# A change to a kernel

A Trainium2 kernel in Tile for eight cores. Each change is traced through the code before it is run; then its result is given, and at the end why.

## The inputs

From the reference program:

~~~python
kernel_name = 'mk_recurrent_d1_jaxref_r2_9564ea'
_drawn_inputs = setup_float32
def setup_float32(seed: int=0):
    np.random.seed(seed)
    _w = jnp.asarray
    def _L0_attn_setup():
        import jax, jax.numpy as jnp
        import numpy as np
        D_MODEL = 1024
        N_HEADS = 16
        HEAD_DIM = D_MODEL // N_HEADS
        SCALE = HEAD_DIM ** (-0.5)
        key = jax.random.key(0)
        ks = jax.random.split(key, 9)
        B, L, D = (4, 2048, D_MODEL)
        s = 1.0 / np.sqrt(D)
        inp = {'x': jax.random.normal(ks[0], (B, L, D), dtype=jnp.float32)}
        inp['Wq'] = jax.random.normal(ks[1], (D, D), dtype=jnp.float32) * s
        inp['bq'] = jnp.zeros((D,), dtype=jnp.float32)
        inp['Wk'] = jax.random.normal(ks[2], (D, D), dtype=jnp.float32) * s
        inp['bk'] = jnp.zeros((D,), dtype=jnp.float32)
        inp['Wv'] = jax.random.normal(ks[3], (D, D), dtype=jnp.float32) * s
        inp['bv'] = jnp.zeros((D,), dtype=jnp.float32)
        inp['Wo'] = jax.random.normal(ks[4], (D, D), dtype=jnp.float32) * s
        inp['bo'] = jnp.zeros((D,), dtype=jnp.float32)
        return inp
    _L0_attn_in = _L0_attn_setup()
    def _L0_ffn_setup():
        import jax, jax.numpy as jnp
        import numpy as np
        E = 8
        K = 2
        CAP = 256
        H = 1024
        F = 4096
        key = jax.random.key(0)
        ks = jax.random.split(key, 6)
        inp = {'hidden_states': jax.random.normal(ks[0], (2, 512, H), jnp.float32), 'router_w': jax.random.normal(ks[1], (E, H), jnp.float32) * (0.01 / np.sqrt(H)), 'w1': jax.random.normal(ks[2], (F, H), jnp.float32) * (1.0 / np.sqrt(H)), 'b1': jax.random.normal(ks[3], (F,), jnp.float32) * 0.01, 'w2': jax.random.normal(ks[4], (H, F), jnp.float32) * (1.0 / np.sqrt(F)), 'b2': jax.random.normal(ks[5], (H,), jnp.float32) * 0.01}
        return inp
    _L0_ffn_in = _L0_ffn_setup()
    _d = {'L0_attn_x': _L0_attn_in['x'], 'L0_attn_Wq': _L0_attn_in['Wq'], 'L0_attn_bq': _L0_attn_in['bq'], 'L0_attn_Wk': _L0_attn_in['Wk'], 'L0_attn_bk': _L0_attn_in['bk'], 'L0_attn_Wv': _L0_attn_in['Wv'], 'L0_attn_bv': _L0_attn_in['bv'], 'L0_attn_Wo': _L0_attn_in['Wo'], 'L0_attn_bo': _L0_attn_in['bo'], 'L0_ffn_router_w': _L0_ffn_in['router_w'], 'L0_ffn_w1': _L0_ffn_in['w1'], 'L0_ffn_b1': _L0_ffn_in['b1'], 'L0_ffn_w2': _L0_ffn_in['w2'], 'L0_ffn_b2': _L0_ffn_in['b2']}
    _x0 = _d['L0_attn_x']
    _d['L0_attn_x'] = jax.random.normal(jax.random.fold_in(jax.random.key(0), 1), (4, 1024, 1024), dtype=_x0.dtype)
    del _x0
    return _d
def setup_float32(seed=0):
    import zlib
    import numpy as np
    out = dict(_drawn_inputs(seed))
    spreads = {'L0_attn_bq': (0.0, 0.432),
     'L0_attn_bk': (0.0, 0.333),
     'L0_attn_bv': (0.0, 0.1),
     'L0_attn_bo': (0.0, 2.0)}
    factors = {'L0_ffn_b1': 8.0, 'L0_ffn_b2': 8.0}
    for name, (base, spread) in spreads.items():
        noise = np.random.default_rng([zlib.crc32(name.encode()), seed]).standard_normal(out[name].shape)
        drawn = base * np.exp(spread * noise) if base else spread * noise
        out[name] = jnp.asarray(drawn.astype(out[name].dtype))
    for name, factor in factors.items():
        out[name] = (out[name] * factor).astype(out[name].dtype)
    return out
def setup_inputs():
    return {k: jnp.asarray(v).astype(jnp.bfloat16) for k, v in setup_float32(0).items()}
~~~

## The kernel

This version passes the check below.

~~~python
import contextlib
import concourse.bass as bass
from concourse import mybir
from concourse.masks import make_identity, make_upper_triangular
ACT = mybir.ActivationFunctionType
ALU = mybir.AluOpType
AX = mybir.AxisListType
BF = mybir.dt.bfloat16
F32 = mybir.dt.float32
U32 = mybir.dt.uint32
I32 = mybir.dt.int32
ALL8 = ("core_a", "core_b", "hbm")
LOW4 = ("core_b", "hbm")
GROUPS = [list(range(8))]
NB = 4
D = 1024
CAP = 256.0
NT = 32
NU = 8
NG = 2
H = 512
W = 256
def input_shard_spec():
    return {
        "L0_attn_Wq": (ALL8, None),
        "L0_attn_Wk": (ALL8, None),
        "L0_attn_Wv": (ALL8, None),
        "L0_attn_Wo": (LOW4, None),
        "L0_attn_bq": (ALL8,),
        "L0_attn_bk": (ALL8,),
        "L0_attn_bv": (ALL8,),
        "L0_attn_bo": (LOW4,),
        "L0_ffn_w1": (ALL8, None),
        "L0_ffn_b1": (ALL8,),
        "L0_ffn_w2": (None, ALL8),
        "L0_ffn_b2": (LOW4,),
    }
def kernel(tc, ins, outs):
    nc = tc.nc
    out = outs[0]
    x = ins["L0_attn_x"]
    xrows = x[:, :, :].rearrange("b l d -> (b l) d")
    xquar = x[:, :, :].rearrange("b l (c d) -> (b l c) d", d=W)
    orows = out[:, :, :].rearrange("b l d -> (b l) d")
    pid_s = nc.sync.partition_id()
    kvd = nc.dram_tensor("kvd", [NB * D, 128], BF)
    TT = nc.vector.tensor_tensor
    TS = nc.vector.tensor_scalar
    STT = nc.vector.scalar_tensor_tensor
    COPY = nc.vector.tensor_copy
    MM = nc.tensor.matmul
    def after(inst, dep):
        tc.add_manual_dep(inst.ins, dep.ins.name, mybir.DependencyInfo(
            mybir.DependencyClass.Sync, mybir.DependencyReason.DATA), reason="pace")
        return inst
    with (
        tc.sbuf_pool(name="const", bufs=1) as cp,
        tc.sbuf_pool(name="big", bufs=1) as bp,
        tc.sbuf_pool(name="work", bufs=2) as wp,
        tc.psum_pool(name="ps", bufs=2) as pp,
        contextlib.ExitStack() as early,
        contextlib.ExitStack() as late,
        tc.manual_schedule(engines={mybir.EngineType.PE, mybir.EngineType.DVE,
                                    mybir.EngineType.Activation, mybir.EngineType.Pool}),
    ):
        ep = early.enter_context(tc.sbuf_pool(name="early", bufs=1))
        pid_v = nc.vector.partition_id()
        rwn = ep.tile([8, D], BF, name="rwn")
        nc.scalar.dma_start(out=rwn[:], in_=ins["L0_ffn_router_w"][:, :])
        wnat = {n: ep.tile([128, D], BF, name="n_" + n) for n in ("Wk", "Wv", "Wq")}
        xs = ep.tile([128, NB, D], BF, name="xs")
        for h in range(2):
            nc.sync.dma_start(out=xs[:, 0, h * 512:(h + 1) * 512],
                              in_=x[0, bass.ds(pid_s * 128, 128), h * 512:(h + 1) * 512])
        for b in range(1, NB):
            nc.sync.dma_start(out=xs[:, b, :], in_=x[b, bass.ds(pid_s * 128, 128), :])
        nc.sync.dma_start(out=wnat["Wk"][:], in_=ins["L0_attn_Wk"][:, :])
        nc.sync.dma_start(out=wnat["Wv"][:], in_=ins["L0_attn_Wv"][:, :])
        bias_b = cp.tile([128, 7], BF, name="bias_b")
        for i, n in enumerate(("bq", "bk", "bv")):
            nc.sync.dma_start(out=bias_b[:, i:i + 1], in_=ins["L0_attn_" + n][:].rearrange("(p o) -> p o", o=1))
        nc.sync.dma_start(
            out=bias_b[:, 3:7], in_=ins["L0_ffn_b1"][:].rearrange("(t p) -> p t", p=128),
            allow_slow_non_contiguous=True)
        w1n = ep.tile([128, 4, D], BF, name="w1n")
        w2n = ep.tile([128, 8, 512], BF, name="w2n")
        won = ep.tile([128, 2, D], BF, name="won")
        bob = cp.tile([128, W], BF, name="bob")
        b2b = cp.tile([128, W], BF, name="b2b")
        ident = cp.tile([128, 128], BF, name="ident")
        make_identity(nc, ident[:])
        ones = cp.tile([128, 128], BF, name="ones")
        nc.vector.memset(ones[:], 1.0)
        triu = ep.tile([128, 128], BF, name="triu")
        make_upper_triangular(nc, triu[:])
        trim = ep.tile([128, 128], BF, name="trim")
        nc.gpsimd.tensor_tensor(out=trim[:], in0=triu[:], in1=ones[:], op=ALU.subtract)
        iota = ep.tile([128, 128], BF, name="iota")
        nc.gpsimd.iota(iota[:], [[1, 128]], base=0, channel_multiplier=0, allow_small_or_imprecise_dtypes=True)
        iota8 = cp.tile([128, 8], F32, name="iota8")
        nc.gpsimd.iota(iota8[:], [[1, 8]], base=0, channel_multiplier=0, allow_small_or_imprecise_dtypes=True)
        iotp = cp.tile([128, 1], F32, name="iotp")
        nc.gpsimd.iota(iotp[:], [[0, 1]], base=0, channel_multiplier=1, allow_small_or_imprecise_dtypes=True)
        iott = ep.tile([128, NT], F32, name="iott")
        nc.gpsimd.iota(iott[:], [[1, NT]], base=0, channel_multiplier=0, allow_small_or_imprecise_dtypes=True)
        iotL = ep.tile([128, 4, 16], BF, name="iotL")
        nc.gpsimd.iota(iotL[:], [[0, 4], [1, 16]], base=1, channel_multiplier=0, allow_small_or_imprecise_dtypes=True)
        iotc = cp.tile([128, 4], F32, name="iotc")
        nc.gpsimd.iota(iotc[:], [[1, 4]], base=0, channel_multiplier=0, allow_small_or_imprecise_dtypes=True)
        mhalf = cp.tile([128, 1], F32, name="mhalf")
        nc.vector.memset(mhalf[:], -0.5)
        onesf = cp.tile([128, H], BF, name="onesf")
        nc.vector.memset(onesf[:], 1.0)
        segm = ep.tile([128, 16, NT], BF, name="segm")
        nc.gpsimd.memset(segm[:], 1.0)
        nc.gpsimd.memset(segm[:, :, 0:1], 0.0)
        def blocks(ap, n=8):
            return [ap[:, k * 128:(k + 1) * 128] for k in range(n)]
        def evac(dst, src, eng):
            if eng == "A":
                return nc.scalar.copy(dst, src)
            if eng == "V":
                return COPY(out=dst, in_=src)
            n = dst.shape[1] // 2
            nc.scalar.copy(dst[:, :n], src[:, :n])
            return COPY(out=dst[:, n:], in_=src[:, n:])
        def transposed(srcs):
            ps = pp.tile([128, 8, 128], BF, name="tps", bufs=2)
            for j, s in enumerate(srcs):
                nc.tensor.transpose(ps[:, j, :], s, ident[:])
            return ps
        def transpose8(dst, srcs, eng):
            return evac(dst, transposed(srcs)[:], eng)
        fillers = []
        def fill(n=1):
            for _ in range(min(n, len(fillers))):
                fillers.pop(0)()
        def ln_part(xt, h, st6=None):
            if st6 is None:
                st6 = wp.tile([128, 2, 6], F32, name="st6")
            nc.vector.bn_stats(out=st6[:, h, :], in_=xt[:, h * 512:(h + 1) * 512])
            return st6
        def ln_stats(xt, stat, rstd, st6=None):
            if st6 is None:
                st6 = ln_part(xt, 0)
            ln_part(xt, 1, st6)
            nc.vector.bn_aggr(out=stat, in_=st6[:])
            TS(out=rstd, in0=stat[:, 1:2], scalar1=1e-5, scalar2=None, op0=ALU.add)
        def ln_rstd(rstd):
            nc.gpsimd.tensor_tensor(out=rstd, in0=rstd, in1=mhalf[:], op=ALU.pow)
        def ln_apply(xt, stat, rstd):
            xn = wp.tile([128, D], BF, name="xn")
            TS(out=xn[:], in0=xt, scalar1=stat[:, 0:1], scalar2=rstd, op0=ALU.subtract, op1=ALU.mult)
            return xn
        block = []
        def meet(stream, dsts):
            leave()
            es = contextlib.ExitStack()
            cc = es.enter_context(tc.collective(
                replica_groups=GROUPS, shared_outs=dsts, shared_ins=[], sems=len(dsts), stream=stream))
            block[:] = [es, cc, iter(cc.sems)]
        def leave():
            if block:
                block[0].close()
                block.clear()
        def exchange(dst, src, **kw):
            cc, recv = block[1], next(block[2])
            inc = cc.remote_dma_broadcast_einops(dst, src, remote_sem=recv, **kw)
            return cc.wait_inc(recv, inc, acquire=[dst], acquire_for_writing=[])
        wT = {}
        def make_wT(n, eng):
            wT[n] = cp.tile([128, 8, 128], BF, name="T_" + n)
            return transpose8(wT[n][:], blocks(wnat[n]), eng)
        stat = ep.tile([128, NB, 2], F32, name="stat")
        rstd = ep.tile([128, NB], F32, name="rstd")
        lps = pp.tile([128, NB + 1, 8], F32, name="sm", bufs=1)
        rT = {}
        xnb = {}
        xT = {}
        def raw_T(b, eng):
            rT[b] = ep.tile([128, 8, 128], BF, name="rT", bufs=2)
            transpose8(rT[b][:], blocks(xs[:, b, :]), eng)
        def logits(b):
            for k in range(8):
                MM(lps[:, b, :], lhsT=rT[b][:, k, :], rhs=rwT[:, k, :], start=(k == 0), stop=(k == 7))
        def normalize(b):
            xnb[b] = ln_apply(xs[:, b, :], stat[:, b, :], rstd[:, b:b + 1])
        def xn_T(xn, eng):
            xo = wp.tile([128, 8, 128], BF, name="xo", bufs=4)
            return xo, transpose8(xo[:], blocks(xn), eng)
        def send_x(b, xo):
            if b == 3:
                xT[b] = x_tile("xT3")
                meet("x3", [xT[b][:]])
            exchange(xT[b][:], xo[:], repeat="R p k t -> S p R k t")
        def own_stats(b, st6=None):
            ln_stats(xs[:, b, :], stat[:, b, :], rstd[:, b:b + 1], st6)
        def x_tile(name):
            return bp.tile([128, 8, 8, 128], BF, name=name, tag="xT", bufs=4)
        gT = {}
        xT[0], xT[1], gT[0], xT[2] = [x_tile(n) for n in ("xT0", "xT1", "gT0", "xT2")]
        pall = ep.tile([128, 8, NB, 4], F32, name="pall")
        sla = ep.tile([128, 8, 112], BF, name="sla")
        meet("head", [t[:] for t in (xT[0], pall, xT[1], sla, gT[0], xT[2])])
        own_stats(0)
        ln_rstd(rstd[:, 0:1])
        part = ln_part(xs[:, 1, :], 0)
        rwT = ep.tile([128, 8, 8], BF, name="rwT")
        rps = pp.tile([128, 8, 8], BF, name="tps", bufs=2)
        for k in range(8):
            nc.tensor.transpose(rps[:, k, :], rwn[:, k * 128:(k + 1) * 128], ident[:8, :8])
        nc.scalar.copy(rwT[:], rps[:])
        raw_T(0, "A")
        for k in range(8):
            MM(lps[:, NB, :], lhsT=ones[:], rhs=rwT[:, k, :], start=(k == 0), stop=(k == 7))
        raw_T(1, "A")
        normalize(0)
        own_stats(1, part)
        xo, _ = xn_T(xnb[0], "V")
        send_x(0, xo)
        logits(0)
        ln_rstd(rstd[:, 1:2])
        own_stats(2)
        raw_T(2, "A")
        logits(1)
        ln_rstd(rstd[:, 2:3])
        own_stats(3)
        raw_T(3, "A")
        logits(2)
        ln_rstd(rstd[:, 3:4])
        normalize(1)
        logits(3)
        lraw = ep.tile([128, NB + 1, 8], F32, name="lraw")
        COPY(out=lraw[:], in_=lps[:])
        lg = ep.tile([128, NB, 8], F32, name="lg")
        top = ep.tile([128, NB, 8], F32, name="top")
        idx = ep.tile([128, NB, 8], U32, name="idx")
        pay = ep.tile([128, NB, 4], F32, name="pay")
        ex4 = ep.tile([128, NB, 8], F32, name="ex4")
        se = ep.tile([128, NB], F32, name="se")
        TT(out=lg[:], in0=lraw[:, NB:NB + 1, :].to_broadcast([128, NB, 8]),
           in1=stat[:, :, 0:1].to_broadcast([128, NB, 8]), op=ALU.mult)
        TT(out=lg[:], in0=lraw[:, 0:NB, :], in1=lg[:], op=ALU.subtract)
        TT(out=lg[:], in0=lg[:], in1=rstd[:].unsqueeze(2).to_broadcast([128, NB, 8]), op=ALU.mult)
        for b in range(NB):
            nc.vector.max(out=top[:, b, :], in_=lg[:, b, :])
        TT(out=ex4[:], in0=top[:], in1=top[:, :, 0:1].to_broadcast([128, NB, 8]), op=ALU.subtract)
        nc.scalar.activation(ex4[:], ex4[:], ACT.Exp)
        xo, _ = xn_T(xnb[1], "A")
        make_wT("Wk", "A")
        make_wT("Wv", "A")
        for b in range(NB):
            nc.vector.max_index(out=idx[:, b, :], in_max=top[:, b, :], in_values=lg[:, b, :])
        COPY(out=pay[:, :, 0:2], in_=idx[:, :, 0:2])
        nc.vector.tensor_reduce(out=se[:], in_=ex4[:], axis=AX.X, op=ALU.add)
        nc.vector.reciprocal(out=se[:], in_=se[:])
        TT(out=pay[:, :, 2:4], in0=ex4[:, :, 0:2], in1=se[:].unsqueeze(2).to_broadcast([128, NB, 2]), op=ALU.mult)
        exchange(pall[:], pay[:], repeat="R p b v -> S p R b v")
        def mine(ap):
            return ap.rearrange("p (b r) -> p b r", r=8)[:, :, bass.ds(pid_v, 1)]
        vals = ep.tile([128, NB, 7], BF, name="vals")
        COPY(out=vals[:, :, 0:1], in_=iotp[:].unsqueeze(1).to_broadcast([128, NB, 1]))
        TS(out=vals[:, :, 1:2], in0=mine(iott[:]), scalar1=1.0, scalar2=None, op0=ALU.add)
        COPY(out=vals[:, :, 3:4], in_=stat[:, :, 0:1])
        COPY(out=vals[:, :, 5:6], in_=rstd[:].unsqueeze(2))
        TT(out=vals[:, :, 4:5], in0=stat[:, :, 0:1], in1=vals[:, :, 3:4], op=ALU.subtract)
        TT(out=vals[:, :, 6:7], in0=rstd[:].unsqueeze(2), in1=vals[:, :, 5:6], op=ALU.subtract)
        send_x(1, xo)
        bias = cp.tile([128, 7], F32, name="bias")
        COPY(out=bias[:], in_=bias_b[:])
        carry = cp.tile([128, NB], F32, name="carry")
        phk = {}
        kvs = {}
        def proj(w, xt, half, at=8, between=None):
            ps = pp.tile([128, 512], F32, name="mm", bufs=3)
            for k in range(8):
                if k == at:
                    between()
                MM(ps[:], lhsT=wT[w][:, k, :], rhs=xt[:, half * 4:half * 4 + 4, k, :],
                   start=(k == 0), stop=(k == 7))
            return ps
        def phi_act(ps, col):
            ex = wp.tile([128, 512], BF, name="phe")
            nc.scalar.activation(ex[:], ps[:], ACT.Exp, bias=bias[:, col:col + 1])
            re = wp.tile([128, 512], BF, name="phr")
            act = nc.scalar.activation(re[:], ps[:], ACT.Relu, bias=bias[:, col:col + 1])
            return ex, re, act
        def phi_sum(ex, re, tag="ph"):
            ph = wp.tile([128, 512], BF, name=tag)
            STT(out=ph[:], in0=ex[:], scalar=1.0, in1=re[:], op0=ALU.min, op1=ALU.add)
            return ph
        psk = {}
        def k_proj(b, half, *inner):
            psk[b, half] = phi_act(proj("Wk", xT[b], half, *inner), 1)
            return psk[b, half][2]
        def k_phi(b, half):
            phk[b, half] = phi_sum(*psk[b, half][:2])
        def k_half(b, half):
            k_proj(b, half)
            k_phi(b, half)
        def v_half(b, half):
            v_proj(b, half)
            v_sum(b, half)
        psv = {}
        def v_proj(b, half, *inner):
            psv[b, half] = proj("Wv", xT[b], half, *inner)
        def v_sum(b, half, between=None):
            kv = ep.tile([128, H], F32, name="kv", bufs=2)
            STT(out=kv[:], in0=psv[b, half][:], scalar=bias[:, 2:3], in1=phk[b, half][:], op0=ALU.add, op1=ALU.mult,
                accum_out=carry[:, b:b + 1] if half == 0 else None)
            kvs[b, half] = ep.tile([128, H], BF, name="kvs", bufs=2)
            if between:
                between()
            nc.vector.tensor_tensor_scan(
                out=kvs[b, half][:], data0=onesf[:], data1=kv[:],
                initial=(0.0 if half == 0 else carry[:, b:b + 1]), op0=ALU.mult, op1=ALU.add)
        def kv_store(b, half):
            ps = pp.tile([128, 4, 128], BF, name="kps", bufs=1)
            for j in range(4):
                nc.tensor.transpose(ps[:, j, :], kvs[b, half][:, j * 128:(j + 1) * 128], ident[:])
            kvt = ep.tile([128, 4, 128], BF, name="kvt", bufs=2)
            nc.scalar.copy(kvt[:], ps[:])
            r0 = b * D + half * H
            nc.sync.dma_start(out=kvd[r0:r0 + H, :].rearrange("(j p) c -> p j c", p=128), in_=kvt[:])
        pe = ep.tile([128, 4, NT], F32, name="pe")
        COPY(out=pe[:].rearrange("p v (b r) -> p v b r", r=8), in_=pall[:].rearrange("p r b v -> p v b r"))
        oh = ep.tile([128, 16, NT], BF, name="oh")
        for j in range(2):
            TT(out=oh[:, j * 8:(j + 1) * 8, :], in0=iota8[:].unsqueeze(2).to_broadcast([128, 8, NT]),
               in1=pe[:, j, :].unsqueeze(1).to_broadcast([128, 8, NT]), op=ALU.is_equal)
        run = ep.tile([128, 16, NT], BF, name="run")
        nc.vector.tensor_tensor_scan(
            out=run[:].rearrange("p a t -> p (a t)"), data0=segm[:].rearrange("p a t -> p (a t)"),
            data1=oh[:].rearrange("p a t -> p (a t)"), initial=0.0, op0=ALU.mult, op1=ALU.add)
        pos = pp.tile([128, 16, NT], F32, name="sm", bufs=1)
        def positions():
            MM(pos[:], lhsT=trim[:], rhs=oh[:], start=True, stop=False)
            MM(pos[:], lhsT=ones[:], rhs=run[:], start=False, stop=False)
            MM(pos[:, 8:16, :], lhsT=ones[:], rhs=run[:, 0:8, NT - 1:NT].to_broadcast([128, 8, NT]),
               start=False, stop=True)
        ev1 = k_proj(0, 0, 6, positions)
        for ft in range(4):
            after(nc.sync.dma_start(out=w1n[:, ft, :], in_=ins["L0_ffn_w1"][ft * 128:(ft + 1) * 128, :]), ev1)
        kp = ep.tile([128, 16, NT], BF, name="kp")
        STT(out=kp[:], in0=pos[:], scalar=CAP, in1=oh[:], op0=ALU.is_le, op1=ALU.mult)
        kj = ep.tile([128, 2, NT], F32, name="kj")
        nc.vector.tensor_reduce(
            out=kj[:], in_=kp[:].rearrange("p (j e) t -> p j t e", j=2), axis=AX.X, op=ALU.add)
        kept = ep.tile([128, NT], BF, name="kept")
        TT(out=kept[:], in0=kj[:, 0, :], in1=kj[:, 1, :], op=ALU.max)
        krun = ep.tile([128, NT], BF, name="krun")
        nc.vector.tensor_tensor_scan(
            out=krun[:], data0=onesf[:, :NT], data1=kept[:], initial=0.0, op0=ALU.mult, op1=ALU.add)
        pj = ep.tile([128, 2, NT], F32, name="pj")
        TT(out=pj[:], in0=kj[:], in1=pe[:, 2:4, :], op=ALU.mult)
        TT(out=vals[:, :, 2:3], in0=mine(pj[:, 0, :]), in1=mine(pj[:, 1, :]), op=ALU.add)
        pk = pp.tile([128, 2, NT], F32, name="sm", bufs=1)
        def slots():
            MM(pk[:, 0, :], lhsT=trim[:], rhs=kept[:], start=True, stop=False)
            MM(pk[:, 0, :], lhsT=ones[:], rhs=krun[:], start=False, stop=True)
            MM(pk[:, 1, :], lhsT=ones[:], rhs=kept[:], start=True, stop=True)
        v_proj(0, 0, 6, slots)
        si = ep.tile([128, 3, NT], I32, name="si")
        STT(out=si[:, 0, :], in0=pk[:, 0, :], scalar=127.0, in1=kept[:], op0=ALU.add, op1=ALU.mult)
        TS(out=si[:, 1, :], in0=si[:, 0, :], scalar1=127, scalar2=None, op0=ALU.bitwise_and)
        TS(out=si[:, 2, :], in0=si[:, 0, :], scalar1=7, scalar2=None, op0=ALU.arith_shift_right)
        hif = ep.tile([128, NB, 1], F32, name="hif")
        COPY(out=hif[:], in_=mine(si[:, 1, :]))
        lof = ep.tile([128, NB, 1], F32, name="lof")
        COPY(out=lof[:], in_=mine(si[:, 2, :]))
        ohl = ep.tile([128, NB, 16], BF, name="ohl")
        TT(out=ohl[:], in0=iotL[:], in1=lof[:].to_broadcast([128, NB, 16]), op=ALU.is_equal)
        rhsB = ep.tile([128, NB, 7, 16], BF, name="rhsB")
        TT(out=rhsB[:], in0=ohl[:].unsqueeze(2).to_broadcast([128, NB, 7, 16]),
           in1=vals[:].unsqueeze(3).to_broadcast([128, NB, 7, 16]), op=ALU.mult)
        ohh = ep.tile([128, NB, 128], BF, name="ohh")
        for b in range(NB):
            eng = nc.gpsimd if b < 2 else nc.vector
            eng.tensor_scalar(out=ohh[:, b, :], in0=iota[:], scalar1=hif[:, b, 0:1], scalar2=None, op0=ALU.is_equal)
        fl = ep.tile([128, 2, NT], F32, name="fl")
        STT(out=fl[:, 0, :], in0=pk[:, 1, :], scalar=0.0, in1=iott[:], op0=ALU.is_gt, op1=ALU.mult)
        TS(out=fl[:, 1, :], in0=pk[:, 1, :], scalar1=128.0, scalar2=64.0, op0=ALU.is_ge, op1=ALU.mult)
        k_proj(0, 1)
        pl = pp.tile([128, 112], F32, name="sm", bufs=1)
        for b in range(NB):
            MM(pl[:], lhsT=ohh[:, b, :], rhs=rhsB[:, b, :, :].rearrange("p v s -> p (v s)"), start=(b == 0), stop=(b == NB - 1))
        slo = ep.tile([128, 112], BF, name="slo")
        ev = COPY(out=slo[:], in_=pl[:])
        after(nc.sync.dma_start(out=wnat["Wq"][:], in_=ins["L0_attn_Wq"][:, :]), ev)
        for i in range(4):
            after(nc.sync.dma_start(out=w2n[:, 2 * i:2 * i + 2, :], in_=ins["L0_ffn_w2"][i * 256:(i + 1) * 256, :].rearrange(
                "(t p) f -> p t f", p=128)), ev)
        exchange(sla[:], slo[:], repeat="R p v -> S p R v")
        w1T = cp.tile([128, 4, 8, 128], BF, name="w1T")
        w2T = cp.tile([128, 4, D], BF, name="w2T")
        woT = cp.tile([128, 8, W], BF, name="woT")
        def fill_w1(ft):
            fillers.append(lambda: transpose8(w1T[:, ft, :, :], blocks(w1n[:, ft, :]), "A"))
        def fill_wo(et):
            fillers.append(lambda: transpose8(woT[:, :, et * 128:(et + 1) * 128], blocks(won[:, et, :]), "V"))
        def fill_w2(hh):
            def go():
                ps = transposed([w2n[:, 2 * hh + j, ft * 128:(ft + 1) * 128] for ft in range(4) for j in range(2)])
                COPY(out=w2T[:, :, hh * 256:(hh + 1) * 256], in_=ps[:].rearrange("p (f j) h -> p f (j h)", j=2))
            fillers.append(go)
        fill_w1(0)
        fillers.append(lambda: make_wT("Wq", "A"))
        for ft in range(1, 4):
            fill_w1(ft)
        for hh in range(4):
            fill_w2(hh)
        for et in range(2):
            fill_wo(et)
        k_phi(0, 0)
        v_sum(0, 0)
        v_proj(0, 1)
        k_proj(1, 0)
        fill()
        sl = ep.tile([128, 7, 16], F32, name="sl")
        def merge(a, b):
            nc.vector.tensor_reduce(out=sl[:, a:b, :].rearrange("p v s -> p (v s)"),
                                    in_=sla[:, :, a * 16:b * 16].rearrange("p r v -> p v r"), axis=AX.X, op=ALU.add)
        merge(0, 3)
        tokf = ep.tile([128, 16], F32, name="tokf")
        STT(out=tokf[:], in0=sl[:, 1, :], scalar=128.0, in1=sl[:, 0, :], op0=ALU.mult, op1=ALU.add)
        tokc = ep.tile([128, 16], F32, name="tokc")
        TS(out=tokc[:], in0=tokf[:], scalar1=-128.0, scalar2=0.0, op0=ALU.add, op1=ALU.max)
        own = ep.tile([128, NG, 1], U32, name="own")
        COPY(out=own[:], in_=tokc[:].rearrange("p (g r) -> p g r", g=NG)[:, :, bass.ds(pid_v, 1)])
        xg = [ep.tile([128, D], BF, name=f"xg{g}") for g in range(NG)]
        gat = []
        for g in range(NG):
            gat.append(nc.gpsimd.indirect_dma_start(
                out=xg[g][:], out_offset=None, in_=xrows,
                in_offset=bass.IndirectOffsetOnAxis(ap=own[:, g, :], axis=0)))
        merge(3, 7)
        gst2 = ep.tile([128, 2, 16], F32, name="gst2")
        slv = sl[:, 3:7, :].rearrange("p (k h) s -> p k h s", h=2)
        TT(out=gst2[:], in0=slv[:, :, 0, :], in1=slv[:, :, 1, :], op=ALU.add)
        gst = ep.tile([128, 2, NG, 1], F32, name="gst")
        for k in range(2):
            COPY(out=gst[:, k, :, :], in_=gst2[:, k, :].rearrange("p (g r) -> p g r", g=NG)[:, :, bass.ds(pid_v, 1)])
        v_proj(1, 0)
        kv_store(0, 0)
        k_phi(0, 1)
        xng = {}
        pq = {}
        def q_proj(g):
            pq[g] = [phi_sum(*phi_act(proj("Wq", gT[g], half), 0)[:2], "pq") for half in range(2)]
        def g_apply(g):
            xng[g] = ln_apply(xg[g][:], gst[:, 0, g, :], gst[:, 1, g, :])
        def send_g(g, xo):
            if g == 1:
                gT[g] = x_tile("gT1")
                meet("x", [gT[g][:]])
            exchange(gT[g][:], xo[:], repeat="R p k t -> S p R k t")
        fill()
        g_apply(0)
        xo, ev = xn_T(xng[0], "V")
        send_g(0, xo)
        v_sum(0, 1)
        k_phi(1, 0)
        k_proj(1, 1)
        fill()
        g_apply(1)
        normalize(2)
        v_proj(1, 1)
        kv_store(0, 1)
        xog1, _ = xn_T(xng[1], "V")
        xo2, _ = xn_T(xnb[2], "A")
        send_x(2, xo2)
        send_g(1, xog1)
        fill()
        v_sum(1, 0)
        kv_store(1, 0)
        fill()
        k_phi(1, 1)
        v_sum(1, 1)
        q_proj(0)
        ix4 = ep.tile([128, 16, 4], F32, name="ix4")
        STT(out=ix4[:], in0=tokc[:].unsqueeze(2).to_broadcast([128, 16, 4]), scalar=4.0,
            in1=iotc[:].unsqueeze(1).to_broadcast([128, 16, 4]), op0=ALU.mult, op1=ALU.add)
        own4 = cp.tile([128, NU, 1], U32, name="own4")
        COPY(out=own4[:], in_=ix4[:].rearrange("p (u a) c -> p u (a c)", u=NU)[:, :, bass.ds(pid_v, 1)])
        hp4 = ep.tile([128, 16, 4], F32, name="hp4")
        TS(out=hp4[:], in0=sl[:, 2, :].unsqueeze(2).to_broadcast([128, 16, 4]),
           scalar1=0.5, scalar2=None, op0=ALU.mult)
        hp = cp.tile([128, NU, 1], F32, name="hp")
        COPY(out=hp[:], in_=hp4[:].rearrange("p (u a) c -> p u (a c)", u=NU)[:, :, bass.ds(pid_v, 1)])
        tok = cp.tile([128, 16], U32, name="tok")
        COPY(out=tok[:], in_=tokc[:])
        toks = cp.tile([128, 16], U32, name="toks")
        tk2 = ep.tile([128, 16], F32, name="tk2")
        TS(out=tk2[:], in0=sl[:, 1, :], scalar1=0.5, scalar2=32768.0, op0=ALU.is_lt, op1=ALU.mult)
        STT(out=toks[:], in0=tokf[:], scalar=-128.0, in1=tk2[:], op0=ALU.add, op1=ALU.add)
        TT(out=fl[:, 1, :], in0=fl[:, 1, :], in1=iott[:], op=ALU.add)
        flm = ep.tile([128, 2], F32, name="flm")
        nc.vector.tensor_reduce(out=flm[:, 0:1], in_=fl[:, 0, :], axis=AX.X, op=ALU.max)
        nc.vector.tensor_reduce(out=flm[:, 1:2], in_=fl[:, 1, :], axis=AX.X, op=ALU.min)
        fli = cp.tile([128, 2], I32, name="fli")
        ev = COPY(out=fli[:], in_=flm[:])
        first = nc.sync.value_load(fli[0:1, 1:2], min_val=0, max_val=127)
        copies = iter(range(NT - 1, -1, -1))
        def copy_tiles(n, dep):
            for t in [t for _, t in zip(range(n), copies)]:
                after(nc.sync.dma_start(
                    out=orows[t * 128:(t + 1) * 128, :], in_=xrows[t * 128:(t + 1) * 128, :], cond=(first <= t)), dep)
        kvg, ctr, hT, s2 = {}, {}, {}, {}
        def copy_rest(_):
            copy_tiles(NT, acts[2])
        def gather_kv(g):
            kvg[g] = lp.tile([128, 8, 128], BF, name="kvg", bufs=2)
            for r in range(8):
                nc.gpsimd.indirect_dma_start(
                    out=kvg[g][:, r, :], out_offset=None, in_=kvd[:, :],
                    in_offset=bass.IndirectOffsetOnAxis(ap=tok[:, g * 8 + r:g * 8 + r + 1], axis=0))
        def gather_x(u):
            nc.gpsimd.indirect_dma_start(
                out=xf[:, u, :], out_offset=None, in_=xquar,
                in_offset=bass.IndirectOffsetOnAxis(ap=own4[:, u, :], axis=0))
        def context(g):
            kps = pp.tile([128, 8, 128], BF, name="tps", bufs=2)
            for r in range(8):
                nc.tensor.transpose(kps[:, r, :], kvg[g][:, r, :], ident[:])
            ctx = lp.tile([128, 2, 4, 4, 128], BF, name="ctx")
            for half in range(2):
                for a in range(2):
                    STT(out=ctx[:, a, 0, 2 * half:2 * half + 2, :], in0=kps[:, half * 4 + a:half * 4 + 4:2, :], scalar=0.125,
                        in1=pq[g][half][:].rearrange("p (i a t) -> p a i t", a=2, t=128)[:, a, :, :],
                        op0=ALU.mult, op1=ALU.mult)
            COPY(out=ctx[:, :, 1, :, :], in_=ctx[:, :, 0, :, :])
            COPY(out=ctx[:, :, 2:4, :, :], in_=ctx[:, :, 0:2, :, :])
            exchange(ctr[g][:], ctx[:].rearrange("p a c i t -> p (a c) i t"), rearrange="R p S i t -> S p R i t")
        acts = {}
        def ffn1(q, then={}, n=0, fts=range(4)):
            if q > 1 and 0 in fts:
                hT[q] = hT[q - 2]
            for ft in fts:
                ps = pp.tile([128, 512], F32, name="mm", bufs=3)
                for k in range(8):
                    MM(ps[:], lhsT=w1T[:, ft, k, :], rhs=gT[q // 2][:, (q % 2) * 4:(q % 2) * 4 + 4, k, :],
                       start=(k == 0), stop=(k == 7))
                act = nc.scalar.activation(hT[q][:, ft, :], ps[:], ACT.Gelu, bias=bias[:, 3 + ft:4 + ft])
                acts[q] = act
                copy_tiles(n, act)
                then.get(ft, lambda: None)()
        def ffn2(u, then={}, n=0):
            yt = lp.tile([128, 2, 2, H], BF, name="yt", bufs=2)
            for a in range(2):
                t0 = (u % 2) * 256 + a * 128
                for h in range(2):
                    ps = pp.tile([128, 512], F32, name="mm", bufs=3)
                    for ft in range(4):
                        MM(ps[:], lhsT=hT[u // 2][:, ft, t0:t0 + 128], rhs=w2T[:, ft, h * H:h * H + H],
                           start=(ft == 0), stop=(ft == 3))
                    ev = nc.scalar.copy(yt[:, a, h, :], ps[:])
                    copy_tiles(n if h else 0, ev)
                    then.get(2 * a + h, lambda: None)()
            exchange(yr[u][:], yt[:].rearrange("p a h (c e) -> p (a h c) e", e=W), rearrange="R p S e -> S p R e")
        def out_proj(u):
            sps = pp.tile([128, W], F32, name="sps", bufs=1)
            for r in range(8):
                MM(sps[:], lhsT=ctr[u // 4][:, r, u % 4, :], rhs=woT[:, r, :], start=(r == 0), stop=(r == 7))
            s2[u] = lp.tile([128, W], F32, name="s2", bufs=4)
            TT(out=s2[u][:], in0=sps[:], in1=bob[:], op=ALU.add)
        def finish_sum(u):
            y = yr[u]
            fin[u] = lp.tile([128, W], F32, name="f", bufs=6)
            TT(out=y[:, 0:4, :], in0=y[:, 0:4, :], in1=y[:, 4:8, :], op=ALU.add)
            TT(out=y[:, 0:2, :], in0=y[:, 0:2, :], in1=y[:, 2:4, :], op=ALU.add)
            TT(out=fin[u][:], in0=y[:, 0, :], in1=y[:, 1, :], op=ALU.add)
            TT(out=fin[u][:], in0=fin[u][:], in1=b2b[:], op=ALU.add)
        def sum7():
            fin[7] = pp.tile([128, W], F32, name="fsum", tag="sps", bufs=1)
            MM(fin[7][:], lhsT=ident[:], rhs=b2b[:], start=True, stop=False)
            for r in range(8):
                MM(fin[7][:], lhsT=ident[:], rhs=yr[7][:, r, :], start=False, stop=(r == 7))
        def finish(u):
            f = fin[u]
            th = lp.tile([128, W], F32, name="th", bufs=2)
            nc.scalar.activation(th[:], f[:], ACT.Tanh, scale=hp[:, u, 0:1])
            sf = s2[u]
            STT(out=sf[:], in0=f[:], scalar=hp[:, u, 0:1], in1=sf[:], op0=ALU.mult, op1=ALU.mult)
            STT(out=sf[:], in0=th[:], scalar=1.0, in1=sf[:], op0=ALU.add, op1=ALU.mult)
            res = lp.tile([128, W], BF, name="res", bufs=2)
            TT(out=res[:], in0=sf[:], in1=xf[:, u, :], op=ALU.add)
            og[u] = ogs[u // 4][:, u % 4, :, :]
            exchange(og[u], res[:], repeat="R p e -> S p R e")
        def scatter(u):
            for a in range(2):
                sc = nc.gpsimd.indirect_dma_start(
                    out=orows, out_offset=bass.IndirectOffsetOnAxis(
                        ap=toks[:, u * 2 + a:u * 2 + a + 1], axis=0),
                    in_=og[u][:, 4 * a:4 * a + 4, :].rearrange("p c e -> p (c e)"), in_offset=None,
                    bounds_check=NB * D - 1, oob_is_err=False)
                tc.declare_no_dep(sc.ins, group="scatter", reason="distinct rows")
                tc.add_to_no_dep_group("scatter", sc.ins)
        def pace(fn, n):
            fn()
            copy_tiles(n, acts[0])
        xf = cp.tile([128, NU, W], BF, name="xf")
        hT[0] = cp.tile([128, 4, H], BF, name="hT0")
        hT[1] = cp.tile([128, 4, H], BF, name="hT1")
        for u in range(NU):
            gather_x(u)
        ffn1(0, {0: lambda: kv_store(1, 1), 1: fill, 2: lambda: pace(fill, 1), 3: lambda: pace(fill, 1)})
        after(nc.sync.dma_start(out=won[:], in_=ins["L0_attn_Wo"][:, :].rearrange("(t p) d -> p t d", p=128)), acts[0])
        after(nc.sync.dma_start(out=bob[:], in_=ins["L0_attn_bo"][:].partition_broadcast(128)), acts[0])
        after(nc.sync.dma_start(out=b2b[:], in_=ins["L0_ffn_b2"][:].partition_broadcast(128)), acts[0])
        copy_tiles(1, k_proj(2, 0))
        k_phi(2, 0)
        v_half(2, 0)
        ffn1(1, {0: fill, 1: lambda: fill(2)}, n=2, fts=(0, 1))
        kv_store(2, 0)
        last = nc.values_load(fli[0:1, 0:1], min_val=0, max_val=NT - 1,
                              skip_runtime_bounds_check_because="a tile index from a max over 0..31")
        def kv_half(b, half):
            k_half(b, half)
            v_half(b, half)
            kv_store(b, half)
        leave()
        with tc.If(last >= 20):
            kv_half(2, 1)
            with tc.If(last >= 24):
                normalize(3)
                send_x(3, xn_T(xnb[3], "V")[0])
                leave()
                kv_half(3, 0)
                with tc.If(last >= 28):
                    kv_half(3, 1)
        leave()
        early.close()
        lp = late.enter_context(tc.sbuf_pool(name="late", bufs=1, reuse_waits="tile"))
        yr, fin, og, ogs = {}, {}, {}, {}
        def y_tiles(us):
            for u in us:
                yr[u] = lp.tile([128, 8, W], BF, name="yr", bufs=4)
            return [yr[u][:] for u in us]
        def meet_last(_):
            for g in range(2):
                ogs[g] = bp.tile([128, 4, 8, W], BF, name="ogs", tag="xT", bufs=4)
            y = y_tiles(range(4, 8))
            o = [ogs[u // 4][:, u % 4, :, :] for u in range(8)]
            meet("late", [o[0], o[1], y[0], o[2], o[3], y[1], o[4], o[5], y[2], y[3], o[6], o[7]])
        for g in range(NG):
            ctr[g] = lp.tile([128, 8, 4, 128], BF, name="ctr", bufs=2)
        y = y_tiles(range(4))
        meet("mid", [y[0], y[1], ctr[0][:], y[2], y[3], ctr[1][:]])
        def both(*calls):
            def go():
                for fn, u in calls:
                    fn(u)
            return go
        gather_kv(0)
        ffn1(1, n=1, fts=(2, 3))
        ffn2(0, n=1)
        ffn2(1, n=1)
        gather_kv(1)
        context(0)
        q_proj(1)
        ffn2(2, {1: both((finish_sum, 0)), 3: both((finish_sum, 1))}, n=1)
        ffn2(3, n=1)
        context(1)
        ffn1(2, {0: both((finish_sum, 2)), 1: both((out_proj, 0)),
                 2: both((finish_sum, 3), (meet_last, 0), (out_proj, 1), (finish, 0)),
                 3: both((finish, 1), (copy_rest, 0))}, n=1)
        ffn2(4, {0: both((out_proj, 2)), 2: both((out_proj, 3), (finish, 2), (scatter, 0))})
        ffn2(5, {0: both((finish, 3)), 1: both((scatter, 1)), 3: both((scatter, 2))})
        ffn1(3, {0: both((out_proj, 4)), 1: both((finish_sum, 4), (scatter, 3)),
                 2: both((finish, 4)), 3: both((finish_sum, 5), (out_proj, 5))})
        ffn2(6, {0: both((finish, 5))})
        scatter(4)
        ffn2(7)
        out_proj(6)
        finish_sum(6)
        finish(6)
        out_proj(7)
        scatter(5)
        sum7()
        finish(7)
        scatter(6)
        scatter(7)
        leave()
~~~

## The check

Each version is built for the chip and then run in the instruction-level simulator with its race detector on. The run must end, and the outputs must be finite and agree with the reference within bounds. A version can fail by a data race, a semaphore race, a deadlock, NaN or inf, wrong values, a read of memory that it has not written, or a refusal by the build. The simulator fills memory that was never written with NaN and refuses most reads of bytes that still belong to an earlier tile. Tile gives a tile its slot at its first write; tiles of one tag take their slots in the order in which the code first writes them, while other ready work may be reordered; a deadlock over slots is found when the kernel is built.

## Change 1, to the kernel above

~~~diff
--- before.py
+++ after.py
@@ -571,16 +571,17 @@
             TT(out=fin[u][:], in0=y[:, 0, :], in1=y[:, 1, :], op=ALU.add)
             TT(out=fin[u][:], in0=fin[u][:], in1=b2b[:], op=ALU.add)
         def sum7():
-            fin[7] = pp.tile([128, W], F32, name="fsum", tag="sps", bufs=1)
-            MM(fin[7][:], lhsT=ident[:], rhs=b2b[:], start=True, stop=False)
+            ps = pp.tile([128, 512], F32, name="mm", bufs=3)
+            fin[7] = ps[:, :W]
+            MM(fin[7], lhsT=ident[:], rhs=b2b[:], start=True, stop=False)
             for r in range(8):
-                MM(fin[7][:], lhsT=ident[:], rhs=yr[7][:, r, :], start=False, stop=(r == 7))
+                MM(fin[7], lhsT=ident[:], rhs=yr[7][:, r, :], start=False, stop=(r == 7))
         def finish(u):
-            f = fin[u]
+            f = fin[u][:]
             th = lp.tile([128, W], F32, name="th", bufs=2)
-            nc.scalar.activation(th[:], f[:], ACT.Tanh, scale=hp[:, u, 0:1])
+            nc.scalar.activation(th[:], f, ACT.Tanh, scale=hp[:, u, 0:1])
             sf = s2[u]
-            STT(out=sf[:], in0=f[:], scalar=hp[:, u, 0:1], in1=sf[:], op0=ALU.mult, op1=ALU.mult)
+            STT(out=sf[:], in0=f, scalar=hp[:, u, 0:1], in1=sf[:], op0=ALU.mult, op1=ALU.mult)
             STT(out=sf[:], in0=th[:], scalar=1.0, in1=sf[:], op0=ALU.add, op1=ALU.mult)
             res = lp.tile([128, W], BF, name="res", bufs=2)
             TT(out=res[:], in0=sf[:], in1=xf[:, u, :], op=ALU.add)
@@ -607,10 +608,10 @@
         after(nc.sync.dma_start(out=won[:], in_=ins["L0_attn_Wo"][:, :].rearrange("(t p) d -> p t d", p=128)), acts[0])
         after(nc.sync.dma_start(out=bob[:], in_=ins["L0_attn_bo"][:].partition_broadcast(128)), acts[0])
         after(nc.sync.dma_start(out=b2b[:], in_=ins["L0_ffn_b2"][:].partition_broadcast(128)), acts[0])
-        copy_tiles(1, k_proj(2, 0))
+        copy_tiles(2, k_proj(2, 0))
         k_phi(2, 0)
         v_half(2, 0)
-        ffn1(1, {0: fill, 1: lambda: fill(2)}, n=2, fts=(0, 1))
+        ffn1(1, {0: fill, 1: lambda: fill(2)}, fts=(0, 1))
         kv_store(2, 0)
         last = nc.values_load(fli[0:1, 0:1], min_val=0, max_val=NT - 1,
                               skip_runtime_bounds_check_because="a tile index from a max over 0..31")
@@ -656,8 +657,8 @@
         ffn2(0, n=1)
         ffn2(1, n=1)
         gather_kv(1)
+        q_proj(1)
         context(0)
-        q_proj(1)
         ffn2(2, {1: both((finish_sum, 0)), 3: both((finish_sum, 1))}, n=1)
         ffn2(3, n=1)
         context(1)
~~~

### Trace

1. The hunks, in order.
 - `sum7`: the accumulator moves from tag `sps` (one buffer, [128, 256] F32) to tag `mm` (three buffers, [128, 512] F32). `fin[7]` becomes the slice `ps[:, :W]` instead of a tile.
 - `finish`: `f = fin[u][:]`, and `f` is passed without a second `[:]`.
 - `copy_tiles(1, k_proj(2, 0))` becomes `copy_tiles(2, ...)`, which concerns sync-queue DMAs from `xrows` to `orows`.
 - `ffn1(1, ..., n=2, fts=(0, 1))` loses `n=2`, so it issues no copies.
 - `q_proj(1)` moves from after `context(0)` to before it. It touches PSUM tag `mm` and the `work` pool tags `phe`, `phr` and `pq`.

2. PSUM banks. The tags of pool `ps` are `tps` 2, `sm` 1, `mm` 3, `kps` 1 and `sps` 1, which is 8 banks. Before the change `fsum` shared tag `sps`; now it shares `mm`. The total stays 8, and a `mm` tile is 512 x 4 = 2048 bytes, exactly one bank. No space is added.

3. Does the new `mm` tile in `sum7` find a free slot? `ffn2(7)` writes four `mm` tiles, each read by `nc.scalar.copy(yt[:, a, h, :], ps[:])`. The tile in `sum7` is the fifth in that sequence, so it takes the slot of the second one of `ffn2(7)`, which ScalarE has evacuated or will evacuate without waiting on anything later. The first matmul in `sum7` waits for that copy. No later `mm` tile follows. This closes.

4. Accumulation in that bank. `MM(fin[7], lhsT=ident[:], rhs=b2b[:], start=True, stop=False)` clears the bits of its own bank, and the eight matmuls over `yr[7][:, r, :]` add onto columns 0..255. The Trainium skill's PSUM page says a first matmul clears bits over the whole 2 KiB bank on the written quadrants; no other group is open in this bank. Columns 256..511 are never written, and `finish(7)` reads only `ps[:, :W]`. No unwritten bytes are read.

5. Operand forms in `finish`. For u = 0..6 `fin[u]` is an SBUF tile and `fin[u][:]` is its access pattern. For u = 7 it is an access pattern sliced by `[:]`; slicing an access pattern again is already done by `og[u][:, 4 * a:4 * a + 4, :]`, where `og[u]` is itself a slice. The STT for u = 7 has one PSUM tensor input (`f`) and one SBUF input (`sf`), within the one-PSUM-input limit. Shapes are [128, 256] on all sides.

6. Freeing `sps`. `out_proj(7)` writes `sps` and its TT with `bob` reads it. Nothing takes the slot afterwards. This removes a wait and adds none.

7. Copy counts. `copies` runs from t = 31 down. The two `pace` calls issue 31 and 30. The old code then issued 1 + 2 x 2 = 5 tiles; the new one issues 2. The later calls are `ffn1(1, n=1)` 2, `ffn2(0)` to `ffn2(3)` 2 each (8), and `ffn1(2)` with `n=1`, until `copy_rest` in its ft 3 calls `copy_tiles(NT, acts[2])`, which drains the iterator. Used before `ffn1(2)`: 2 + 2 + 2 + 8 = 14; the remaining 18 go out there. All 32 tiles are still issued, and the first `scatter(0)` is written in `ffn2(4)`, after `copy_rest`. `zip(range(n), copies)` stops at the exhausted range before taking from `copies`, so no tile is lost at a call boundary, and n = 0 takes none. The copies stay complete and ahead of the scatters.

8. The move of `q_proj(1)`. Inputs first: `gT[1]` is received by `exchange` in `send_g(1, xog1)`, long before; `wT["Wq"]` is made by the second filler. Both exist. The `mm`, `phe` and `phr` tiles have readers that precede each reuse, provided the DVE gets through `phi_sum`.

9. Does `phi_sum` find its output slot? The lines are `ph = wp.tile([128, 512], BF, name=tag)` with `tag` = `"pq"`, in `tc.sbuf_pool(name="work", bufs=2)`. There are two slots for `pq`. `q_proj(0)` builds a list over `half in range(2)`:
 - half 0 takes slot 0, `pq[0][0]`;
 - half 1 takes slot 1, `pq[0][1]`.
 Could `pq` share slots with `ph`, keyed by the Python variable name? Then `k_phi(2, 0)`, written between `q_proj(0)` and `context(0)`, would already need a slot held by `pq[0]`. The version that passes therefore uses the name as the tag, and the count is two slots for `pq` alone.

10. Who releases those slots? The only reader of `pq[0]` is `context(0)`: `in1=pq[g][half][:].rearrange(...)` in four STTs on VectorE. No earlier line reads it, so both slots stay held until those STTs complete.

11. Before the change the VectorE order was the STTs of `context(0)`, then the two `phi_sum` STTs of `q_proj(1)`. Slot 0 was free after the half 0 reads and slot 1 after the half 1 reads. After the change the order is:
 - `phi_sum` for `pq[1][0]`, needing slot 0, held by `pq[0][0]`;
 - `phi_sum` for `pq[1][1]`, needing slot 1, held by `pq[0][1]`;
 - the STTs of `context(0)`, which would release both.
 The first write waits for an instruction that stands behind it on the same engine.

12. Can VectorE work be reordered past it? `tc.manual_schedule(engines={... mybir.EngineType.DVE ...})` lists VectorE, so its instructions keep the written order. Both the blocked write and the releasing reads are `nc.vector.scalar_tensor_tensor`. Also, `pq[0]` as a Python entry is kept, so `context(0)` still names the old tiles and their release still depends on those reads. The cycle is closed: write of `pq[1][0]` -> release of `pq[0][0]` -> STTs of `context(0)` -> write of `pq[1][0]` ahead in order.

13. Does the conditional region in between change this? Its blocks call `kv_half`, `normalize` and `send_x`, none of which touch tag `pq`. `early.close()` releases pool `early`, not `work`. Neither frees a `pq` slot.

14. Weighing. The PSUM move in `sum7`, the access-pattern form and the copy pacing all close. The move of `q_proj(1)` asks for a third live `pq` tile with two slots and places the releasing reads behind the request on an engine held to program order. This is independent of timing and data, and a slot cycle is found when the kernel is built, before any value is computed. The forecast is a deadlock over the slots of `pq`.

Verdict before the run: it deadlocks (chance of passing: 3 in 100).

### Result

The version deadlocked.

~~~text
concourse.bass_interp.DeadlockException: Deadlock detected!
Tile pq_1266 (needed by I-1267, InstTensorScalarPtr from kernel.py::290) is waiting for a slot of tag 'pq' (without tag= or offset=, a tile's tag is its name) of pool 'work' (bufs=2); all of that tag's slots are held by pq_729, pq_744.
If the tiles on a line above must be live at the same time, raise bufs= for their tag or give some of them another tag.
Core 0, ins I-1282, InstTensorScalarPtr from kernel.py::290 deadlocked waiting for instruction I-1267, InstTensorScalarPtr from kernel.py::290 to start in instruction I-1282
Core 0, ins I-1293, InstTensorScalarPtr from kernel.py::528 deadlocked waiting for instruction I-1282, InstTensorScalarPtr from kernel.py::290 to start in instruction I-1293
Core 0, ins I-1294, InstTensorScalarPtr from kernel.py::528 deadlocked waiting for instruction I-1293, InstTensorScalarPtr from kernel.py::528 to start in instruction I-1294
Core 0, ins I-1295, InstTensorScalarPtr from kernel.py::528 deadlocked waiting for instruction I-1293, InstTensorScalarPtr from kernel.py::528 to start in instruction I-1295
Core 0, ins I-1297, InstTensorCopy from kernel.py::531 deadlocked waiting for instruction I-1293, InstTensorScalarPtr from kernel.py::528 to complete in instruction I-1297
Core 0, ins I-1297, InstTensorCopy f
~~~

## Trying a fix

Step 11 found it: pq_1266, written by I-1267, is `pq[1][0]`; pq_729 and pq_744 are `pq[0]`, and I-1293 is a reader in `context(0)`. Four tiles must be live, so three slots would not do; tag `ph` has two idle slots of equal shape.

~~~diff
--- before.py
+++ after.py
@@ -447,5 +447,5 @@
         pq = {}
         def q_proj(g):
-            pq[g] = [phi_sum(*phi_act(proj("Wq", gT[g], half), 0)[:2], "pq") for half in range(2)]
+            pq[g] = [phi_sum(*phi_act(proj("Wq", gT[g], half), 0)[:2], ("pq", "ph")[g]) for half in range(2)]
         def g_apply(g):
             xng[g] = ln_apply(xg[g][:], gst[:, 0, g, :], gst[:, 1, g, :])
~~~

The two tiles of `q_proj(1)` take the slots of `ph`, whose last readers are the `v_sum` instructions written earlier, some inside the If arms; no later line asks for `ph`. The `pq` slots then serve `q_proj(0)` alone. No bytes are added. The remaining risk is slot reuse across the join, which `phe`, `phr` and `mm` already practise, or a fault of the `sum7` hunk that the deadlock hid. Both look small. Chance of passing: 91 in 100.

The patched version passed the check.

The run confirms that four slots over the tags `pq` and `ph` let the build finish with `q_proj(1)` ahead of `context(0)`. The patch cures the fault for the check and keeps all of the change; it was not run on a chip. It gives up only the separation of `pq` from `ph`, whose readers stand earlier on VectorE. A tag for `pq[1]` alone would also break the cycle, at 2048 more bytes per partition, if SBUF has room for them; that was not run.

## Why change 1 failed

A tile keeps its slot until its last reader is done, and `tc.manual_schedule(engines={...})` holds VectorE to the written order. Where the next first write into a full tag and the reads that would release its slot are both on such an engine, the reads must therefore be written first. The first is Tile's rule, the second comes from the code, and the message names the tiles that hold the slots. In the passing kernel `context(0)` stood before `q_proj(1)`, so both slots of `pq` had their last reads ahead of the new writes.

On a chip. The build stops while the instructions are being ordered, so no program exists and nothing reaches a chip.

The trace in hindsight. The forecast was right. Steps 9 to 12 decided it: two `pq` slots, readers only in `context(0)`, and VectorE held to written order.

Step 14 counts short where it says "a third live `pq` tile". The new order needs four live at once, two of `pq[0]` and two of `pq[1]`, so one more slot would only have moved the wait to `pq[1][1]`.

Step 6 is false where it says the change "adds none". By step 3 the `mm` tile of `sum7` is the fifth after the four of `ffn2(7)`, so with three slots its first matmul gains a wait on the `nc.scalar.copy` of the second. That wait is harmless.

The recounts in steps 2 and 7 hold: 8 banks, 5 copies against 2, then 14 used and 18 left. The patched version keeps the other edits and passes with all of them together, though no run tested one alone.

To carry over. When a call that allocates tiles is moved ahead of the last reader of the same tag on a manually scheduled engine, count all the tiles that must be live before that reader runs against `bufs`, and check that the releasing reads stand before any write that needs their slot in the engine's order.
